# A change to a kernel

A Trainium2 kernel in raw Bass. Each change is traced through the code before it is run; then its result is given, and at the end why.

## The inputs

From the reference program:

~~~python
kernel_name = 'mk_gnn_ffn_d1_gnn_r64_75e456'
~~~

The reference program's inputs, by name, type and shape:

~~~text
x: float32 [10000, 1024]
src: int32 [5000]
dst: int32 [5000]
L0_gnn_rms_w: float32 [1024]
L0_gnn_W_down: float32 [1024, 256]
L0_gnn_Wl: float32 [256, 256]
L0_gnn_Wr: float32 [256, 256]
L0_gnn_att: float32 [4, 64]
L0_gnn_W_up: float32 [256, 1024]
L0_ffn_expert_tokens: float32 [8, 1024]
L0_ffn_W1: float32 [8, 1024, 64]
L0_ffn_b1: float32 [8, 64]
L0_ffn_W2: float32 [8, 64, 64]
L0_ffn_b2: float32 [8, 64]
L0_ffn_W3: float32 [8, 64, 1024]
L0_ffn_b3: float32 [8, 1024]
~~~

## The kernel

This version passes the check below. Parts that the changes do not touch are left out, as marked.

~~~python
from contextlib import ExitStack
import concourse.bass as bass
from concourse import mybir
N, D = 10000, 1024
E = 5000
HID, H = 256, 4
HD = HID // H
NE, EH = 8, 64
P, J = 125, 4
G = P * J
NG = N // G
KD = D // 128
KH = HID // 128
MF = NE * EH // 128
HALF = 512
# ... lines 16 to 19 left out
CB = 4
NB = NC // CB
SPLIT = 112
LN_EPS, RMS_EPS = 1e-5, 1e-6
SLOPE = 0.2
TABLE = N + E // 2
CPG = NC // NG
MAPW = 100
NAX = 3
NROW = NG * J
# ... lines 30 to 36 left out
NT = (N + NE * (NE - 1) // 2 * (TT - 1)) // TT
NX, NI, AHEAD = 8, 16, 5
NCX, NSM = 6, 8
# ... lines 40 to 49 left out
def wait(engine, sem, value):
    if isinstance(value, int) and value <= 0:
        return
    engine.wait_ge(sem, value)
def build(nc, x, src, dst, rms_w, w_down, wl, wr, att, w_up, tok, w1, b1, w2, b2, w3, b3, out):
    ctx = ExitStack()
    with ctx:
        origin = (nc.sbuf_base + 31) // 32 * 32
        def put(name, shape, dt, at):
            return nc.alloc_sbuf_tensor_at(name, shape, dt, offset=origin + at)
        def run_of(at, *items):
            made = []
            for name, shape, dt in items:
                made.append(put(name, shape, dt, at))
                size = 2 if dt == BF16 else 4
                for n in shape[1:]:
                    size *= n
                at += (size + 31) // 32 * 32
            return (*made, at)
        def sem(name):
            return ctx.enter_context(nc.semaphore(name))
        psum = ctx.enter_context(nc.psum_tensor("psum", [128, 8 * HALF], F32))
# ... lines 72 to 74 left out
        rows_x1 = nc.dram_tensor("rows_x1", [N, D], F32)
        lists = nc.dram_tensor("lists", [(PAIRS + 1) * CAP, CARD], I32)
        att_bc, stat, mv, var, rstd, nbias, at_wr = run_of(
            0,
            ("att_bc", [P, HID], F32), ("stat", [P, J, 12], F32), ("mv", [P, 2, J, 2], F32),
            ("var", [P, 2, J], F32), ("rstd", [P, 2, J], F32), ("nbias", [P, 2, J], F32))
        (wr_hi, wr_lo, tok_c, s0, neg_half, rmsw, tie, pair_mask,
         tri, not_before, ones, base, bcap, summing, m2, from_idx, cards, score, rank, sel, slot,
         t_col, dup_mask, dup_rest, scat_idx, row_of_edge, idx_now, row_now, atb) = run_of(
            at_wr,
            ("wr_hi", [128, KH, HID], F32R), ("wr_lo", [128, KH, HID], F32R), ("tok_c", [128, KD, NE], F32),
            ("s0", [P, NG, J, NE], F32), ("neg_half", [P, J], F32), ("rmsw", [128, KD], F32),
# ... lines 87 to 89 left out
            ("from_idx", [128, NG, J], I32), ("cards", [P, NG, J, CARD], I32),
# ... lines 91 to 94 left out
        (dst_col, dst_next_col, src_idx, dst_idx, trash, last_of_chunk, eq_last, earlier,
         pe_pair, pexp, flags, through, chunk_flags, at0) = run_of(
# ... lines 97 to 102 left out
        (beats, ties, onehot, steps, slot_f, edges_end) = run_of(
# ... lines 104 to 106 left out
        (gl1, h1_hi, h1_lo, gl2, gl2_hi, gl2_lo, sel_st, routed_end) = run_of(
# ... lines 108 to 111 left out
        xn1, xn_end = run_of(routed_end, ("xn1", [128, D], F32))
        idx_in = put("idx_in", [128, NI, NS, CARD], I32, edges_end)
        cards_f, idx_in_f = cards[:, :, :, :].bitcast(F32), idx_in[:, :, :, :].bitcast(F32)
        (ident, b3_hl, sel_t, b1p, b2p, b_raw, tile_tab, at1) = run_of(
            at0,
            ("ident", [128, 128], F32), ("b3_hl", [128, D], F32R), ("sel_t", [128, NE, NE], F32),
            ("b1p", [128, NE, NE], F32), ("b2p", [128, NE, NE], F32), ("b_raw", [128, 2, NE], F32),
            ("tile_tab", [1, 4, NT], I32))
        wup_hi, wup_lo, w1_tab, at2 = run_of(
            at1,
            ("wup_hi", [128, KH, D], F32R), ("wup_lo", [128, KH, D], F32R),
            ("w1_tab", [128, NE, 2, KD, EH], F32R))
        wup_raw = put("wup_raw", [128, KH, D], F32, at1 + KH * D * 4)
        w1_raw = put("w1_raw", [128, NE, 2, KD, EH], F32, at1 + 2 * KH * D * 4)
        xt_hi, xt_lo, _ = run_of(at1, ("xt_hi", [128, KD, TT], F32R), ("xt_lo", [128, KD, TT], F32R))
        w2_tab, at3 = run_of(at2, ("w2_tab", [128, SLOTS, 2 * EH], F32R))
        w2_raw = put("w2_raw", [128, SLOTS, 2 * EH], F32, at2)
        (ax, axt_hi, axt_lo, ht_hi, ht_lo, trow, wdx, wdx_hi, wd_lo, wl_hi, wl_lo, wd_raw, wlr_raw, a_end) = run_of(
            at2,
            ("ax", [P, NAX, J * D], F32),
            ("axt_hi", [128, 4, J * P], F32R), ("axt_lo", [128, 4, J * P], F32R),
            ("ht_hi", [128, 2, KH * P], F32R), ("ht_lo", [128, 2, KH * P], F32R),
            ("trow", [P, 2, J * 2 * HID], F32), ("wdx", [128, KD, HID + NE], F32),
            ("wdx_hi", [128, KD, WX], F32R), ("wd_lo", [128, KD, HID], F32R),
            ("wl_hi", [128, KH, HID], F32R), ("wl_lo", [128, KH, HID], F32R),
            ("wd_raw", [128, KD, HID], F32), ("wlr_raw", [128, KH, 2 * HID], F32))
        idx_rows, idx_f, own_rows, sentinel, setup_end = run_of(
            at1,
            ("idx_rows", [2 * NC, 3, P + 1], I32), ("idx_f", [2 * NC, 3, P + 1], F32),
            ("own_rows", [MAPW, N // MAPW], I32), ("sentinel", [128, SENT], I32))
        assert setup_end <= at1 + KH * D * 4
        tok_rows = put("tok_rows", [NE, D], F32, at1 + 2 * KH * D * 4)
        before_raw, ones_raw, rest_raw, bcap_i, p_i, b3_hi, b3_raw, late_end = run_of(
            a_end,
            ("before_raw", [P, P], F32), ("ones_raw", [128, 128], F32), ("rest_raw", [P, P], F32),
            ("bcap_i", [P, PAIRS], I32), ("p_i", [P, 1], I32), ("b3_hi", [2 * NE, D], F32R),
            ("b3_raw", [2 * NE, D], F32))
        pad = put("pad", [128, PADW], F32, at2)
        xls, xld, dst_row, at4 = run_of(
            at2, ("xls", [128, NC, HV], F32), ("xld", [P, NC, HID], F32), ("dst_row", [P + 1, E], I32))
        td, msg, at5 = run_of(
            at4, ("td", [128, TD, CG, 2 * HID], F32), ("msg", [P, 2, 2, CG, HID], F32))
        zmat, _ = run_of(at5, ("zmat", [P, NC, NC], F32))
        wup_t, _ = run_of(at5, ("wup_t", [128, 2, 2, HID], F32))
        hd_hi, hd_lo, b_end = run_of(
            at5 + NC * NC * 4, ("hd_hi", [128, 2, KH * P], F32R), ("hd_lo", [128, 2, KH * P], F32R))
        max_t, seg, tips, tip_row, carried, carried_t, _ = run_of(
            at4, ("max_t", [2 * NC, 2, P], F32), ("seg", [2 * NC, 2, 2, P], F32), ("tips", [2 * NC, 2, 2], F32),
            ("tip_row", [H, 3, 2 * NC], F32), ("carried", [H, 2, 2 * NC + 1], F32), ("carried_t", [2 * NC, 2, H], F32))
        tot, rden, lsb, carry, sums_end = run_of(
            at_wr,
# ... lines 163 to 168 stand in the diff
            ("aggt_hi", [128, 2, KH, G], F32R), ("aggt_lo", [128, 2, KH, G], F32R), ("cx5", [P, J, D], F32))
        at_cx0 = (nc.sbuf_usable_end - origin - J * D * 4) // 32 * 32
        at_cx1 = at_cx0 - J * D * 4
        cx = [put("cx0", [P, J, D], F32, at_cx0), put("cx1", [P, J, D], F32, at_cx1),
              put("cx2", [P, J, D], F32, at4 - J * D * 4), cx3, cx4, cx5]
        xb, xn0, w3_raw, w3_hi, w3_lo, st_w1, st_w2, r_end = run_of(
            at3,
            ("xb", [128, NX, NS, D], F32), ("xn0", [128, D], F32), ("w3_raw", [128, N3, D], F32), ("w3_hi", [128, 2, D], F32R),
            ("w3_lo", [128, 2, D], F32R),
            ("st_w1", [128, 2, 2, KD, 128], F32R), ("st_w2", [128, 2, 2, 128], F32R))
        xn = [xn0, xn1]
        assert c_end <= at4 - J * D * 4 and smat_end <= at_cx0 and edges_end + NI * NS * CARD * 4 <= at0 and xn_end <= at0, (c_end, at_cx0, edges_end, xn_end, at0)
        assert origin + max(late_end, b_end, r_end) <= nc.sbuf_usable_end, (a_end, b_end, r_end, nc.sbuf_usable_end - origin)
        consts = sem("consts")
        raw_idx, raw_small, raw_wa, raw_wlr, raw_wup = (
            sem("raw_idx"), sem("raw_small"), sem("raw_wa"), sem("raw_wlr"), sem("raw_wup"))
        raw_w1, w1_hi = sem("raw_w1"), sem("w1_hi")
        raw_dst_row, raw_w2 = sem("raw_dst_row"), sem("raw_w2")
        setup_v, setup_t, setup_p = sem("setup_v"), sem("setup_t"), sem("setup_p")
        first_loaded = [sem(f"first_loaded{j}") for j in range(J)]
        ax_loaded = [sem(f"ax_loaded{b}") for b in range(NAX)]
        a_bn, a_aggr, a_var, a_rstd = sem("a_bn"), sem("a_aggr"), sem("a_var"), sem("a_rstd")
        a_tp, a_hi, a_lo, a_mm = sem("a_tp"), sem("a_hi"), sem("a_lo"), sem("a_mm")
        a_hev, a_s0, a_ht, a_hhi, a_hlo = sem("a_hev"), sem("a_s0"), sem("a_ht"), sem("a_hhi"), sem("a_hlo")
        a_lr, a_xev = sem("a_lr"), sem("a_xev")
        wd_sums, wd_centred, wd_ready = sem("wd_sums"), sem("wd_centred"), sem("wd_ready")
        t_stored = [sem("t_stored0"), sem("t_stored1")]
        gathered = [sem(f"gathered{t}") for t in range(TD)]
        b_split_s = sem("b_split_s")
        b_xld, b_leak, b_mul, b_red = sem("b_xld"), sem("b_leak"), sem("b_mul"), sem("b_red")
        b_max, b_max_t, b_seg, b_tip, b_carried, b_back, b_exp = (
            sem("b_max"), sem("b_max_t"), sem("b_seg"), sem("b_tip"), sem("b_carried"), sem("b_back"), sem("b_exp"))
        b_zsel, b_v, b_l, b_lsb = sem("b_zsel"), sem("b_v"), sem("b_l"), sem("b_lsb")
        b_sb, b_num, b_den, b_self, b_out = sem("b_sb"), sem("b_num"), sem("b_den"), sem("b_self"), sem("b_out")
        wd_split, wlr_split, b_flags = sem("wd_split"), sem("wlr_split"), sem("b_flags")
        b_slope = sem("b_slope")
        b_ht, b_hhi, b_hlo, b_xr = sem("b_ht"), sem("b_hhi"), sem("b_hlo"), sem("b_xr")
        b_mask, carry_put, up_ready = sem("b_mask"), sem("carry_put"), sem("up_ready")
        map_copied, map_put, map_loaded = sem("map_copied"), sem("map_put"), sem("map_loaded")
        rows_stored = sem("rows_stored")
        tok_loaded, tok_tp, tok_split = sem("tok_loaded"), sem("tok_tp"), sem("tok_split")
        sent_put = sem("sent_put")
        wupt_tp, wupt_cp, m2_mm = sem("wupt_tp"), sem("wupt_cp"), sem("m2_mm")
        cx_loaded = [sem(f"cx_loaded{b}") for b in range(NCX)]
        x1_put = [sem(f"x1_put{b}") for b in range(3)]
# ... lines 214 to 216 left out
        c_atp, c_ahi, c_alo, c_scm, c_up, c_upv = (
            sem("c_atp"), sem("c_ahi"), sem("c_alo"), sem("c_scm"), sem("c_up"), sem("c_upv"))
        c_bn, c_aggr, c_var, c_rstd, c_nb = sem("c_bn"), sem("c_aggr"), sem("c_var"), sem("c_rstd"), sem("c_nb")
# ... lines 220 to 255 left out
        def wup_piece(n):
            k, cols = n // 2, slice(HALF * (n % 2), HALF * (n % 2 + 1))
# ... lines 258 to 260 left out
        def x1_stores(b):
            return 32 * ((NG - b + 2) // 3 + (b == (NG - 1) % 3))
# ... lines 263 to 268 left out
        T_STORED = [32 * (NG // 2), 32 * (NG // 2) + 32]
# ... lines 270 to 273 left out
        def _(sp):
            def load_x(g):
                wait(sp, a_tp, 2 * J * (g - NAX + 1))
                wait(sp, a_bn, 2 * J * (g - NAX + 1))
                for rows in (slice(0, SPLIT), slice(SPLIT, P)):
                    sp.dma_start(ax[rows, g % NAX, :], x_g[g, rows, :]).then_inc(ax_loaded[g % NAX], 16)
            def first_rows(j):
                for rows in (slice(0, SPLIT), slice(SPLIT, P)):
                    sp.dma_start(ax[rows, 0, D * j:D * (j + 1)], x_g[0, rows, D * j:D * (j + 1)]
                                 ).then_inc(first_loaded[j], 16)
            def store_table(g, halves):
                n = J // halves
                for half in range(halves):
                    sp.wait_ge(a_hev, J * g + n * (half + 1))
                    sp.wait_ge(a_xev, J * g + n * (half + 1))
                    columns = slice(2 * HID * n * half, 2 * HID * n * (half + 1))
                    for rows in (slice(0, SPLIT), slice(SPLIT, P)):
                        sp.dma_start(t_g[g, rows, columns], trow[rows, g % 2, columns]).then_inc(t_stored[g % 2], 16)
# ... lines 292 to 320 left out
            sp.dma_start(pad[P:128, 0:NAX * J * D].rearrange("p (a d) -> p a d", d=D),
                         b3_hl[P:128, :].bitcast(F32).unsqueeze(1).broadcast_to([128 - P, NAX * J, D])
# ... lines 323 to 327 left out
            for g in range(NG):
                if g >= 1:
                    store_table(g - 1, 1)
                if g + NAX < NG:
# ... lines 332 to 338 left out
            store_table(NG - 1, 2)
# ... lines 340 to 349 left out
            def store_rows(b, par):
                sp.wait_ge(b_out, b + 1)
                for rows in (slice(0, SPLIT), slice(SPLIT, P)):
# ... lines 353 to 358 left out
            def store_x1(g, columns):
                sp.wait_ge(c_upv, 8 * g + 2 * columns.stop)
                b = g % NCX
                for rows in (slice(0, SPLIT), slice(SPLIT, P)):
                    sp.dma_start(x1_g[g, rows, D * columns.start:D * columns.stop],
                                 cx[b][rows, columns, :].rearrange("p j d -> p (j d)")).then_inc(x1_put[g % 3], 16)
            for g in range(NG):
                if g < NG - 1:
                    store_x1(g, slice(0, J))
                else:
                    store_x1(g, slice(0, J // 2))
                    store_x1(g, slice(J // 2, J))
# ... lines 371 to 398 left out
            for par in range(2):
                sp.wait_ge(list_put[par], 16 * J * (NG // 2))
# ... lines 401 to 422 left out
        def _(pool):
# ... lines 424 to 442 left out
            def late_consts():
# ... lines 444 to 449 left out
                pool.iota(cards[:, :, :, 0], [[G, NG], [1, J]], base=0, channel_multiplier=J)
# ... lines 451 to 465 left out
            def rstd_a(g):
                pool.wait_ge(a_var, g + 1)
                wait(pool, a_hev, J * (g - 1))
                pool.tensor_tensor(rstd[:, g % 2, :], var[:, g % 2, :], neg_half[:, :], ALU.pow).then_inc(a_rstd, 1)
# ... lines 470 to 492 left out
            for g in range(NG):
                put_map(g)
                if g + 3 < NG:
# ... lines 496 to 524 left out
            def rstd_c(g, columns, at):
                pool.wait_ge(c_var, at)
                pool.tensor_tensor(cards_f[:, g, columns, 1], var[:, g % 2, columns], neg_half[:, columns], ALU.pow
                                   ).then_inc(c_rstd, 1)
            def enlist(g, first=0, past=J):
                pool.wait_ge(c_slot, g + 1)
                pool.wait_ge(c_nb, g + 1 if past < J or g < NG - 1 else NG + 1)
                if g == 0:
                    pool.wait_ge(sent_put, 16 * (CARD * (PAIRS + 1) * CAP // (128 * SENT)))
                for j in range(first, past):
# ... lines 535 to 545 left out
            for g in range(NG):
                if g >= 1:
                    rstd_c(g - 1, slice(0, J), g)
                if g + 2 < NG:
# ... lines 550 to 554 left out
            rstd_c(NG - 1, slice(0, J // 2), NG)
            enlist(NG - 1, 0, J // 2)
            rstd_c(NG - 1, slice(J // 2, J), NG + 1)
            enlist(NG - 1, J // 2, J)
# ... lines 559 to 597 left out
        def _(act):
            def high(n):
                act.wait_ge(a_tp, n + 1)
                wait(act, a_mm, n - 3)
                act.activation(axt_hi[:, n % 4, :], T_A[n % 3][:, 0:J * P], ACT.Copy).then_inc(a_hi, 1)
            def own_part(i):
                return (i // J) % 2, slice(2 * HID * (i % J) + HID, 2 * HID * (i % J + 1))
            def left_part(i):
                return (i // J) % 2, slice(2 * HID * (i % J), 2 * HID * (i % J) + HID)
            def scale_rows(i):
# ... lines 608 to 612 left out
                par, columns = own_part(i)
                act.activation(trow[:, par, columns], H_A[i % 2][0:P, 0:HID], ACT.Copy,
                               scale=rstd[:, g % 2, i % J:i % J + 1]).then_inc(a_hev, 1)
            def high_h(i):
                act.wait_ge(a_ht, i + 1)
                wait(act, a_lr, i - 1)
                act.activation(ht_hi[:, i % 2, :], HT_A[:, 0:KH * P], ACT.Copy).then_inc(a_hhi, 1)
            def empty_left(i):
                act.wait_ge(a_lr, i + 1)
                par, columns = left_part(i)
                act.activation(trow[:, par, columns], X_A[i % 2][0:P, 0:HID], ACT.Copy).then_inc(a_xev, 1)
            def high_w1(k):
                act.wait_ge(raw_w1, 16 * KD)
                hi, _, raw = w1_piece(k)
                act.activation(hi, raw, ACT.Copy).then_inc(w1_hi, 1)
            act.wait_ge(tok_tp, 1)
            act.activation(wdx[:, :, HID:HID + NE], X_A[0][:, 0:KD * NE].rearrange("p (k e) -> p k e", e=NE), ACT.Copy
# ... lines 630 to 632 left out
            for half in range(2):
                ks = slice(KD // 2 * half, KD // 2 * (half + 1))
                act.wait_ge(wd_centred, half + 1)
                act.activation(wdx_hi[:, ks, 0:HID + NE], wdx[:, ks, :], ACT.Copy).then_inc(wd_split, 1)
            act.wait_ge(raw_wlr, 16 * 2)
            act.activation(wl_hi[:, :, :], wlr_raw[:, :, 0:HID], ACT.Copy).then_inc(wlr_split, 1)
            for i in range(NROW):
# ... lines 640 to 650 left out
                if i == 0:
                    act.wait_ge(wlr_split, 2)
                    act.activation(wr_hi[:, :, :], wlr_raw[:, :, HID:2 * HID], ACT.Copy).then_inc(wlr_split, 1)
            high_h(NROW - 1)
            empty_left(NROW - 1)
            def split_piece(b):
# ... lines 657 to 660 left out
                act.activation(hi, raw, ACT.Copy).then_inc(b_split_s, 1)
            def turned_up(n):
                act.wait_ge(wupt_tp, n + 1)
                wait(act, m2_mm, n - 1)
                act.activation(wup_t[:, n % 2, :, :].rearrange("p k h -> p (k h)"), TU, ACT.Copy).then_inc(wupt_cp, 1)
            def slope(b):
# ... lines 667 to 669 left out
                act.activation(msg[:, t % 2, :, :, :], messages(t % 2), ACT.Copy, scale=SLOPE).then_inc(b_slope, 1)
            def high_d(c):
                act.wait_ge(b_ht, c + 1)
                wait(act, b_xr, c - 1)
                act.activation(hd_hi[:, c % 2, :], HTD[c % 2][:, 0:KH * P], ACT.Copy
                               ).then_inc(b_hhi, 1)
            def body_b(b, t):
                if 0 <= b - WS0 < 2 * KH:
                    split_piece(b)
                wait_gathered(act, b, t)
                act.activation(xld[:, bass.ds(CG * b, CG), :], td[0:P, t, :, 0:HID], ACT.Copy).then_inc(b_xld, 1)
                for q in range(CG):
                    high_d(CG * b + q)
                if 0 <= b - WP0 < 4:
                    turned_up(b - WP0)
                if b >= 1:
                    slope(b - 1)
            batches_of_gathers(act, body_b)
            slope(NBG - 1)
            act.wait_ge(b_max, 5)
            act.activation(pexp[:, :, :, :], pe_pair[:, :, :, :], ACT.Exp).then_inc(b_exp, 1)
            act.wait_ge(b_exp, 1)
            def weigh_own(b):
                for q in range(CB):
                    for h in range(H):
                        piece = xld[:, bass.ds(CB * b + q, 1), HD * h:HD * (h + 1)].rearrange("p c d -> p (c d)")
                        last = act.activation(piece, piece, ACT.Copy,
                                              scale=pexp[:, 1, h, bass.ds(CB * b + q, 1)])
                last.then_inc(b_self, 1)
            def load_cx(g):
                for rows in (slice(0, SPLIT), slice(SPLIT, P)):
                    act.dma_start(cx[g % NCX][rows, :, :].rearrange("p j d -> p (j d)"), x_g[g, rows, :]).then_inc(cx_loaded[g % NCX], 16)
            with act.Fori(0, 6) as b:
                weigh_own(b)
            act.wait_ge(b_lsb, 2)
            load_cx(0)
            with act.Fori(6, NB) as b:
                weigh_own(b)
            act.wait_ge(rows_stored, 32 * NB)
            act.wait_ge(agg_loaded[0], 16 * J)
            load_cx(1)
            def split_agg(g):
                for m in range(KH):
# ... lines 713 to 731 stand in the diff
                wait(act, r_tp, 4 * t)
                for s in range(NS):
                    act.activation(xn[s][:, :], xb[:, b, s, :], ACT.Identity, bias=idx_in_f[:, t % NI, s, 2:3],
                                   scale=idx_in_f[:, t % NI, s, 1:2]).then_inc(r_xn, 1)
            def high_r(t, q):
                act.wait_ge(r_tp, 4 * t + q + 1)
                wait(act, r_h1, 4 * (t - 1) + q + 1)
                act.activation(xt_hi[:, 2 * q:2 * q + 2, :].rearrange("p k n -> p (k n)"), T_R[q % 2], ACT.Copy
                               ).then_inc(r_hi, 1)
            def gelu_1(t, pair):
                act.wait_ge(r_h1, 4 * (t + 1))
                wait(act, r_h1lo, t)
                act.activation(gl1[:, :], H1[:, 0:TT], ACT.Gelu, bias=b1_of(pair)).then_inc(r_g1, 1)
                act.wait_ge(r_g1, t + 1)
                wait(act, r_h2, t)
                act.activation(h1_hi[:, :], gl1[:, :], ACT.Copy).then_inc(r_h1hi, 1)
            def gelu_2(t, pair):
                act.wait_ge(r_h2, t + 1)
                wait(act, r_y, 4 * (t - 1))
                act.activation(gl2[:, t % 2, :], H2[:, 0:TT], ACT.Gelu, bias=b2_of(pair)).then_inc(r_g2, 1)
                act.wait_ge(r_g2, t + 1)
                act.activation(gl2_hi[:, t % 2, :], gl2[:, t % 2, :], ACT.Copy).then_inc(r_g2hi, 1)
            def high_w3(t):
                act.wait_ge(w3_in, 32 * (t + 1))
                wait(act, r_y, 4 * (t - 1))
                act.activation(w3_hi[:, t % 2, :], w3_raw[:, t % N3, :], ACT.Copy).then_inc(r_w3hi, 1)
            def b1_of(pair):
                return b1p[:, :, :].rearrange("p i j -> p (i j)")[:, bass.ds(pair, 1)]
            def b2_of(pair):
                return b2p[:, :, :].rearrange("p i j -> p (i j)")[:, bass.ds(pair, 1)]
            def choose(t, pair):
                wait(act, r_y, 4 * (t - 1))
                act.activation(sel_st[:, t % 2, :],
                               sel_t[:, :, :].rearrange("p i j -> p (i j)")[:, bass.ds(pair, 1)].broadcast_to([128, 128]),
                               ACT.Copy).then_inc(r_sel, 1)
            def pair_of(t):
                return act.value_load(tile_tab[0:1, 3, t:t + 1], min_val=0, max_val=PAIRS - 1)
            act.wait_ge(r_tab, 1)
            for b in range(3):
                act.wait_ge(x1_put[b], x1_stores(b))
# ... lines 772 to 788 left out
        def _(dve):
            def bn(g, par, piece, src_tile, done):
                j, n = piece // 2, piece % 2
                dve.bn_stats(stat[:, j, 6 * n:6 * n + 6],
                             src_tile[:, HALF * n:HALF * (n + 1)]).then_inc(done, 1)
            def moments(g, par, bn_sem, aggr_sem, var_sem, scale, shift, first=0, past=J, more=0):
                dve.wait_ge(bn_sem, 8 * g + 2 * past)
                dve.sem_inc(turns, 1)
                for j in range(first, past):
                    last = dve.bn_aggr(mv[:, par, j, :], stat[:, j, :])
                last.then_inc(aggr_sem, 1)
                dve.wait_ge(aggr_sem, g + 1 + more)
                dve.tensor_scalar(var[:, par, first:past], mv[:, par, first:past, 1], scale, shift, ALU.mult, ALU.add
                                  ).then_inc(var_sem, 1)
            def bn_a(g, piece):
# ... lines 804 to 809 left out
                bn(g, g % 2, piece, ax[:, g % NAX, D * (piece // 2):D * (piece // 2 + 1)], a_bn)
            def moments_a(g):
                wait(dve, a_rstd, g - 1)
                moments(g, g % 2, a_bn, a_aggr, a_var, 1.0 + RMS_EPS, LN_EPS * RMS_EPS)
# ... lines 814 to 821 left out
            def score_part(i):
                dve.wait_ge(a_hev, i + 1)
                dve.tensor_reduce(s0[:, i // J, i % J, :],
                                  H_A[i % 2][0:P, HID:HID + 2 * NE].rearrange("p (v e) -> p e v", v=2),
                                  AX.X, ALU.add).then_inc(a_s0, 1)
# ... lines 827 to 831 left out
            dve.tensor_tensor(summing[:, :], ident[:, 0:NE], ident[:, NE:2 * NE], ALU.add)
            dve.wait_ge(raw_wa, 16 * 2)
            for k in range(KD):
                last = dve.tensor_scalar(wdx[:, k, 0:HID], wd_raw[:, k, :], rmsw[:, k:k + 1], None, ALU.mult)
# ... lines 836 to 843 left out
            for half in range(2):
                ks = slice(KD // 2 * half, KD // 2 * (half + 1))
                dve.scalar_tensor_tensor(wdx[:, ks, :],
                                         X_A[1][:, 0:HID + NE].unsqueeze(1).broadcast_to([128, KD // 2, HID + NE]),
                                         -1.0 / D, wdx[:, ks, :], ALU.mult, ALU.add).then_inc(wd_centred, 1)
            for half in range(2):
                ks = slice(KD // 2 * half, KD // 2 * (half + 1))
# ... lines 851 to 858 left out
            def indices_setup():
                dve.wait_ge(setup_t, 1)
                dve.wait_ge(setup_p, 2)
                dve.tensor_scalar(src_idx[0:P, :], turned_idx[0:P, 0, :], 2.0, None, ALU.mult)
# ... lines 863 to 871 left out
                dve.tensor_scalar(flags[:, :, :], flags[:, :, :], FAR, None, ALU.mult)
                dve.tensor_tensor(dst_next_col[:, :], dst_next_col[:, :], dst_col[0:P, :],
                                  ALU.is_equal).then_inc(setup_v, 1)
                dve.tensor_scalar(eq_last[:, :], dst_col[0:P, :], -1.0, trash[:, 0:1], ALU.mult, ALU.add
                                  ).then_inc(setup_v, 1)
                dve.wait_ge(setup_v, 7)
                dve.tensor_tensor(dst_next_col[:, :], dst_next_col[:, :], eq_last[:, :],
                                  ALU.mult).then_inc(setup_v, 1)
                dve.wait_ge(setup_v, 8)
                dve.tensor_tensor(scat_idx[:, :], dst_col[0:P, :], dst_next_col[:, :], ALU.add
                                  ).then_inc(setup_v, 1)
            def late_setup(k):
# ... lines 884 to 891 left out
                elif k == 4:
# ... lines 893 to 896 left out
                    dve.tensor_scalar(dup_rest[:, :], dup_mask[:, :], -1.0, 1.0, ALU.mult, ALU.add
# ... lines 898 to 903 left out
                    dve.tensor_scalar(base[:, :], bcap_i[:, :], ident[0:P, 0:1], None, ALU.mult)
                elif k == 5:
# ... lines 906 to 908 left out
                    dve.tensor_tensor(sel_t[:, :, :], summing[:, :].unsqueeze(2).broadcast_to([128, NE, NE]),
                                      summing[:, :].unsqueeze(1).broadcast_to([128, NE, NE]), ALU.add)
# ... lines 911 to 914 left out
                elif k == 6:
                    dve.wait_ge(setup_v, 11)
                    dve.tensor_scalar(b3_raw[:, :], b3_raw[:, :], dup_rest[:, 0:1], None, ALU.mult
                                      ).then_inc(setup_v, 1)
                elif k == 7:
                    dve.wait_ge(setup_v, 12)
                    dve.scalar_tensor_tensor(b3_hl[0:2 * NE, :], b3_hi[:, :].bitcast(F32), dup_mask[:, 0:1],
                                             b3_raw[:, :], ALU.mult, ALU.add).then_inc(setup_v, 1)
            for i in range(NROW):
# ... lines 924 to 928 left out
                if g + 1 < NG:
# ... lines 930 to 933 left out
                if g + 1 < NG:
# ... lines 935 to 968 left out
            def sum_scores(b):
# ... lines 970 to 975 left out
                dve.tensor_tensor(rows, rows, att_bc[:, :].unsqueeze(1).broadcast_to([P, 2 * CG, HID]),
                                  ALU.mult).then_inc(b_mul, 1)
                dve.wait_ge(b_mul, b + 1)
                for kind in range(2):
                    dve.tensor_reduce(
                        pe_pair[:, kind, :, bass.ds(CG * b, CG)].rearrange("p h c -> p c h"),
                        msg[:, par, kind, :, :].rearrange("p c (h d) -> p c h d", h=H),
                        AX.X, ALU.add).then_inc(b_red, 1)
# ... lines 984 to 1001 left out
            for q in range(2):
                dve.wait_ge(b_max, q + 2)
                dve.tensor_tensor_scan(seg[:, 0, q, :], flags[:, 0, :], max_t[:, q, :], FAR, ALU.add, ALU.max
                                       ).then_inc(b_seg, 1)
                dve.tensor_tensor_scan(seg[:, 1, q, ::-1], flags[:, 1, ::-1], max_t[:, q, ::-1], FAR, ALU.add,
# ... lines 1007 to 1016 left out
            dve.tensor_tensor_scan(carried[:, 0, 1:2 * NC + 1], tip_row[:, 1, :], tip_row[:, 0, :], FAR,
                                   ALU.add, ALU.max)
            dve.tensor_tensor_scan(carried[:, 1, 0:2 * NC][:, ::-1], tip_row[:, 2, ::-1], tip_row[:, 0, ::-1], FAR,
                                   ALU.add, ALU.max).then_inc(b_tip, 1)
# ... lines 1021 to 1024 left out
            for way in range(2):
                for q in range(2):
                    dve.scalar_tensor_tensor(seg[:, way, q, :], through[:, way, :],
                                             carried_t[:, way, 2 * way + q:2 * way + q + 1], seg[:, way, q, :],
                                             ALU.add, ALU.max).then_inc(b_carried, 1)
# ... lines 1030 to 1034 left out
            dve.scalar_tensor_tensor(earlier[:, 1:NC], dst_row[0:NC, P - 1:E - P:P], last_of_chunk[:, 0:1],
                                     earlier[:, 1:NC], ALU.is_equal, ALU.mult).then_inc(b_mask, 1)
# ... lines 1037 to 1047 left out
            def weigh(b):
                rows = xls[0:P, bass.ds(CB * b, CB), 0:HID].rearrange("p c (h d) -> p c h d", h=H)
                dve.tensor_tensor(rows, rows,
                                  pexp[:, 0, :, bass.ds(CB * b, CB)].rearrange("p h c -> p c h").unsqueeze(3)
                                  .broadcast_to([P, CB, H, HD]), ALU.mult).then_inc(b_v, 1)
# ... lines 1053 to 1057 left out
                                  dst_col[:, CB * b:CB * (b + 1)].unsqueeze(2).broadcast_to([P + 1, CB, P]),
                                  ALU.is_equal).then_inc(b_sb, 1)
            for b in range(NSM):
                same_segment(b)
            dve.wait_ge(b_l, 1)
            dve.tensor_copy(lsb[:, :], bank[3][0:NC, 0:HV]).then_inc(b_lsb, 1)
            dve.wait_ge(b_l, 2)
            dve.tensor_copy(carry[:, :], bank[4][0:NC, 0:HV]).then_inc(b_lsb, 1)
            def finish(b, par):
                sums = psum[0:P, 4 * HALF * par:4 * HALF * (par + 1)].rearrange("p (q n) -> p q n", q=CB)
                own = pexp[:, 1, :, bass.ds(CB * b, CB)].rearrange("p h c -> p c h")
                rows = xld[:, bass.ds(CB * b, CB), :]
                by_head = rows.rearrange("p q (h d) -> p q h d", h=H)
                dve.wait_ge(b_num, b + 1)
                dve.scalar_tensor_tensor(tot[:, :, :], sums[:, :, HID:HV], 1e-16, own, ALU.add, ALU.add
                                         ).then_inc(b_den, 1)
                dve.wait_ge(b_self, b + 1)
                dve.tensor_tensor(rows, sums[:, :, 0:HID], rows, ALU.add).then_inc(b_den, 1)
                dve.wait_ge(b_den, 3 * b + 1)
                dve.reciprocal(rden[:, :, :], tot[:, :, :]).then_inc(b_den, 1)
                if isinstance(b, int) and b + NSM < NB:
                    same_segment(b + NSM)
                dve.wait_ge(b_den, 3 * b + 3)
                dve.tensor_tensor(by_head, by_head, rden[:, :, :].unsqueeze(3).broadcast_to([P, CB, H, HD]),
                                  ALU.mult).then_inc(b_out, 1)
            for par in range(2):
                finish(par, par)
            with dve.Fori(1, NB // 2 - 1) as i:
                for par in range(2):
                    finish(2 * i + par, par)
            for par in range(2):
                finish(NB - 2 + par, par)
            dve.wait_ge(rows_stored, 32 * NB)
            def low_agg(g, m):
                dve.wait_ge(c_ahi, KH * g + m + 1)
                dve.tensor_tensor(aggt_lo[:, g % 2, m, :], T_C[m][:, 0:G], aggt_hi[:, g % 2, m, :].bitcast(F32),
                                  ALU.subtract).then_inc(c_alo, 1)
            def residual(g, u):
                j, n = u // 2, u % 2
                if u == 0:
                    dve.wait_ge(cx_loaded[g % NCX], 32 * (g // NCX + 1))
# ... lines 1099 to 1113 stand in the diff
                dve.wait_ge(c_scm, g + 1)
                both = SC[0:P, 0:J * 2 * NE].rearrange("p (j v e) -> p j v e", j=J, v=2)
                dve.tensor_tensor(score[:, :, :], s0[:, g, :, :], both[:, :, 0, :], ALU.add).then_inc(c_half, 1)
                dve.wait_ge(c_half, g + 1)
                dve.tensor_tensor(score[:, :, :], score[:, :, :], both[:, :, 1, :], ALU.add).then_inc(c_score, 1)
            def greater(g):
                dve.wait_ge(c_score, g + 1)
                dve.tensor_tensor(beats[:, :, :, :], other, own, ALU.is_gt).then_inc(c_route, 1)
            def equal(g):
                dve.tensor_tensor(ties[:, :, :, :], other, own, ALU.is_equal).then_inc(c_route, 1)
            def break_ties(g):
                dve.wait_ge(c_route, 7 * g + 2)
                dve.tensor_tensor(ties[:, :, :, :], ties[:, :, :, :],
                                  tie[:, :, :].unsqueeze(1).broadcast_to([P, J, NE, NE]), ALU.mult).then_inc(c_route, 1)
            def all_beats(g):
                dve.wait_ge(c_route, 7 * g + 3)
                dve.tensor_tensor(beats[:, :, :, :], beats[:, :, :, :], ties[:, :, :, :], ALU.add).then_inc(c_route, 1)
            def rank_of(g):
                dve.wait_ge(c_route, 7 * g + 4)
                dve.tensor_reduce(rank[:, :, :], beats[:, :, :, :], AX.X, ALU.add).then_inc(c_route, 1)
            def pick(g):
                dve.wait_ge(c_route, 7 * g + 5)
                dve.tensor_scalar(sel[:, :, :], rank[:, :, :], 2.0, None, ALU.is_lt).then_inc(c_route, 1)
            def both(g):
                dve.wait_ge(c_route, 7 * g + 6)
                dve.tensor_tensor(ties[:, :, :, :], sel[:, :, :].unsqueeze(3).broadcast_to([P, J, NE, NE]),
                                  sel[:, :, :].unsqueeze(2).broadcast_to([P, J, NE, NE]), ALU.mult).then_inc(c_route, 1)
            def bucket(g):
                dve.wait_ge(c_route, 7 * g + 7)
                wait(dve, c_rk2, g - 1)
                dve.tensor_tensor(onehot[:, g % 2, :, :].rearrange("p j (a b) -> p j a b", a=NE), ties[:, :, :, :],
                                  pair_mask[:, :, :].unsqueeze(1).broadcast_to([P, J, NE, NE]), ALU.mult
                                  ).then_inc(c_oh, 1)
            def place(g):
                dve.wait_ge(c_rk1, g + 1)
                dve.tensor_tensor(steps[:, :, :], ranks, onehot[:, g % 2, :, :].bitcast(F32), ALU.mult
                                  ).then_inc(c_prod, 1)
            def slots(g):
                dve.wait_ge(c_prod, 2 * g + 1)
                dve.tensor_reduce(slot_f[:, :], steps[:, :, :], AX.X, ALU.add).then_inc(c_prod, 1)
            def slot_numbers(g):
                dve.wait_ge(c_prod, 2 * g + 2)
                wait(dve, list_put[g % 2], 16 * J * (g // 2))
                dve.tensor_copy(slot[:, g % 2, :], slot_f[:, :]).then_inc(c_slot, 1)
            for m in range(KH):
                low_agg(0, m)
            for g in range(NG):
                more = g + 1 < NG
                sum_score(g)
                if g >= 1:
                    place(g - 1)
                residual(g, 0)
                greater(g)
                if g >= 1:
                    slots(g - 1)
# ... lines 1169 to 1187 stand in the diff
                if more:
                    low_agg(g + 1, 0)
                residual(g, 5)
# ... lines 1191 to 1210 stand in the diff
            dve.wait_ge(c_rk2, NG)
            dve.tensor_tensor(count, ranks[:, 0, :], bcap[:, :], ALU.subtract).then_inc(r_col, 1)
            dve.wait_ge(r_col, 1)
            dve.tensor_scalar(tiles_of.bitcast(I32), count, float(TT - 1), None, ALU.add).then_inc(r_col, 1)
            dve.wait_ge(r_col, 2)
            dve.tensor_scalar(below.bitcast(I32), tiles_of.bitcast(I32), 8, None, ALU.logical_shift_right
                              ).then_inc(r_col, 1)
            dve.wait_ge(r_col, 3)
            dve.tensor_copy(tiles_of, below.bitcast(I32)).then_inc(r_col, 1)
            dve.wait_ge(r_col, 4)
            dve.tensor_tensor_scan(ends, tiles_of, tiles_of, 0.0, ALU.add, ALU.max).then_inc(r_col, 1)
            dve.wait_ge(r_col, 5)
            dve.tensor_scalar(below, ends, t_col[:, 0:1], None, ALU.is_le).then_inc(r_col, 1)
            dve.wait_ge(r_col, 6)
            dve.tensor_tensor(starts, ends, below, ALU.mult)
            dve.tensor_reduce(col[:, 0:1], below, AX.X, ALU.add).then_inc(r_col, 1)
            dve.wait_ge(r_col, 7)
            dve.tensor_reduce(col[:, 1:2], starts, AX.X, ALU.max)
            dve.tensor_scalar(col[:, 2:3], col[:, 0:1], float(CAP), None, ALU.mult)
            dve.tensor_scalar(where[:, 0:1].bitcast(I32), col[:, 0:1], float(LAST_PAIR), None, ALU.min
                              ).then_inc(r_col, 1)
            dve.wait_ge(r_col, 8)
            dve.tensor_scalar(col[:, 3:4], col[:, 1:2], -1.0, t_col[:, 0:1], ALU.mult, ALU.add)
            dve.tensor_scalar(where[:, 1:2].bitcast(I32), where[:, 0:1].bitcast(I32), 3, None, ALU.logical_shift_right)
            dve.tensor_scalar(where[:, 2:3].bitcast(I32), where[:, 0:1].bitcast(I32), 7, None, ALU.bitwise_and)
            dve.tensor_copy(col[:, 7:8], where[:, 0:1].bitcast(I32)).then_inc(r_col, 1)
            dve.wait_ge(r_col, 9)
            dve.tensor_scalar(col[:, 3:4], col[:, 3:4], float(CAP // TT - 1), float(TT), ALU.min, ALU.mult)
            dve.tensor_copy(col[:, 5:6], where[:, 1:2].bitcast(I32))
            dve.tensor_copy(col[:, 8:9], where[:, 2:3].bitcast(I32)).then_inc(r_col, 1)
            dve.wait_ge(r_col, 10)
            dve.tensor_tensor(col[:, 4:5], col[:, 2:3], col[:, 3:4], ALU.add)
            dve.tensor_scalar(col[:, 6:7], col[:, 8:9], -1.0, None, ALU.add).then_inc(r_col, 1)
            dve.wait_ge(r_row, 1)
            dve.tensor_copy(tile_tab[:, :, :], SC[0:1, 0:4 * 128].rearrange("a (q t) -> a q t", q=4)[:, :, 0:NT]
                            ).then_inc(r_tab, 1)
            def low_r(t, q):
                dve.wait_ge(r_hi, 4 * t + q + 1)
                dve.tensor_tensor(xt_lo[:, 2 * q:2 * q + 2, :].rearrange("p k n -> p (k n)"), T_R[q % 2],
                                  xt_hi[:, 2 * q:2 * q + 2, :].rearrange("p k n -> p (k n)").bitcast(F32),
                                  ALU.subtract).then_inc(r_lo, 1)
# ... lines 1252 to 1255 left out
            def result(t, u):
# ... lines 1257 to 1259 left out
                dve.scalar_tensor_tensor(piece, Y[u], 0.5, piece, ALU.mult, ALU.add).then_inc(r_res, 1)
# ... lines 1261 to 1290 left out
            for t in range(NT):
                more = t + 1 < NT
                low_r(t, 2)
                low_r(t, 3)
                if more:
# ... lines 1296 to 1302 left out
                if more:
# ... lines 1304 to 1313 left out
        def _(pe):
# ... lines 1315 to 1324 left out
            def turn(n):
# ... lines 1326 to 1332 left out
                for k in range(4):
                    at = D * j + 128 * (4 * half + k)
                    last = pe.transpose(T_A[n % 3][:, P * k:P * (k + 1)], ax[:, g % NAX, at:at + 128], ident[0:P, 0:P])
                last.then_inc(a_tp, 1)
            def down(i, half):
# ... lines 1338 to 1345 left out
                for k in range(4 * half, 4 * half + 4):
                    at = slice(P * (k % 4), P * (k % 4 + 1))
# ... lines 1348 to 1360 left out
            def left(i):
# ... lines 1362 to 1367 left out
                for m in range(KH):
                    rows = slice(P * m, P * (m + 1))
# ... lines 1370 to 1422 left out
            def add_rows(b, t):
# ... lines 1424 to 1440 left out
                for q in range(CG):
# ... lines 1442 to 1445 left out
                    for kind in range(2):
                        for m in range(KH):
                            rows = slice(P * m, P * (m + 1))
# ... lines 1449 to 1459 left out
            for n, columns in enumerate((tips[:, :, :].rearrange("p a q -> p (a q)"), chunk_flags[:, 0, :],
                                         chunk_flags[:, 1, :])):
                last = pe.transpose(bank[2][0:H, 2 * NC * n:2 * NC * (n + 1)], columns, ident[0:2 * NC, 0:2 * NC])
# ... lines 1463 to 1499 left out
            def scores(g):
                pe.wait_ge(c_alo, KH * (g + 1))
                wait(pe, c_score, g)
                for j in range(J):
                    rows = slice(P * j, P * (j + 1))
# ... lines 1505 to 1510 left out
            def up(g, u):
                wait(pe, c_upv, 8 * g + u - 3)
                j, n = u // 2, u % 2
                for m in range(KH):
                    rows, cols = slice(P * j, P * (j + 1)), slice(HALF * n, HALF * (n + 1))
# ... lines 1516 to 1518 left out
            def count(columns, weights, j, g):
                width = columns.stop - columns.start
                return pe.matmul(ranks[:, columns, :], weights[0:P, 0:P],
                                 onehot[:, g % 2, j:j + 1, :].broadcast_to([P, width, PAIRS]),
                                 start=False, stop=False, skip_group_check=True)
            def ranks_in(g):
                pe.wait_ge(c_oh, g + 1)
                pe.matmul(ranks, tri[:, 0:P], onehot[:, g % 2, :, :], start=False, stop=False, skip_group_check=True)
                for j in range(J - 1):
                    last = count(slice(j + 1, J), ones, j, g)
                last.then_inc(c_rk1, 1)
            def ranks_past(g):
# ... lines 1531 to 1533 left out
                for j in range(1, J):
                    last = count(slice(0, j), ones, j, g)
# ... lines 1536 to 1540 left out
            for g in range(NG):
# ... lines 1542 to 1548 left out
                if g + 1 < NG:
# ... lines 1550 to 1554 left out
                if g == NG - 1:
# ... lines 1556 to 1561 left out
            ranks_past(NG - 1)
# ... lines 1563 to 1591 left out
            def down(t, u):
# ... lines 1593 to 1598 left out
                rows, cols = slice(128 * s, 128 * (s + 1)), slice(HALF * n, HALF * (n + 1))
# ... lines 1600 to 1626 left out
def kernel(**inputs):
# ... lines 1628 to 1636 left out
    args.append(nc.dram_tensor("out_0", (N, D), F32, kind="ExternalOutput").ap())
# ... lines 1638 to 1640 left out
~~~

## The check

Each version is built for the chip and then run in the instruction-level simulator with its race detector on. The run must end, and the outputs must be finite and agree with the reference within bounds. A version can fail by a data race, a semaphore race, a deadlock, NaN or inf, wrong values, a read of memory that it has not written, or a refusal by the build. The simulator fills memory that was never written with NaN and refuses most reads of bytes that still belong to an earlier tile. The race detector takes semaphore waits and drains, with what follows from them, as order. Queue order serves between TensorE's matmuls and transposes, except in the row-tile case below; on another engine it does not order a compute instruction's write after an earlier compute instruction's read, whatever the distance. It also counts as data races, when nothing orders them, two engines on one PSUM bank and 32-partition quadrant, reads included; two matmuls from different row tiles of one tiling mode into one bank and quadrant; and two Pool instructions in which different Q7 cores both read or both write the same 16 partitions, the cores being counted from each operand's start partition. A wait on an engine's compute instruction covers its earlier compute instructions. Most reads of SBUF or PSUM bytes last written under another tensor's name are refused, padding included.

## Change 1, to the kernel above

~~~diff
--- before.py
+++ after.py
@@ -163,6 +163,7 @@
             ("tot", [P, CB, H], F32), ("rden", [P, CB, H], F32), ("lsb", [NC, HV], F32), ("carry", [NC, HV], F32))
         smat, smat_end = run_of(at4, ("smat", [P + 1, NSM, CB, P], F32))
         assert sums_end <= at_wr + 2 * KH * HID * 4
+        unused = put("unused", [P, D], F32, at4)
         cx3, cx4, agg, aggt_hi, aggt_lo, cx5, c_end = run_of(
             at3,
             ("cx3", [P, J, D], F32), ("cx4", [P, J, D], F32), ("agg", [128, 2, J, HID], F32),
@@ -713,19 +714,32 @@
                     act.wait_ge(c_atp, KH * g + m + 1)
                     wait(act, c_up, 8 * (g - 1))
                     act.activation(aggt_hi[:, g % 2, m, :], T_C[m][:, 0:G], ACT.Copy).then_inc(c_ahi, 1)
+            def row_stats(g, j):
+                n, row, sums = J * g + j, cx[g % NCX][:, j, :], stat[:, g % 2, :]
+                act.wait_ge(c_upv, 8 * g + 2 * j + 2)
+                wait(act, c_nb, g - 1)
+                act.activation(unused[:, :], row, ACT.Copy, accum_out=sums[:, j:j + 1]).then_inc(c_aggr, 1)
+                act.wait_ge(c_aggr, 2 * n + 1)
+                act.activation(sums[:, J + j:J + j + 1], sums[:, j:j + 1], ACT.Copy, scale=-1.0 / D).then_inc(c_aggr, 1)
+                act.wait_ge(c_aggr, 2 * n + 2)
+                act.activation(unused[:, :], row, ACT.Square, bias=sums[:, J + j:J + j + 1],
+                               accum_out=sums[:, 2 * J + j:2 * J + j + 1]).then_inc(c_bn, 1)
             split_agg(0)
             for g in range(2, NCX):
                 load_cx(g)
             for g in range(NG):
+                row_stats(g, 0)
                 if g + 1 < NG:
                     split_agg(g + 1)
                 if 2 <= g and g + NCX - 2 < NG:
                     act.wait_ge(x1_put[(g - 2) % 3], 32 * ((g - 2) // 3 + 1))
-                    act.wait_ge(c_bn, 8 * (g - 1))
+                    act.wait_ge(c_bn, J * (g - 1))
                     load_cx(g + NCX - 2)
                 if g == S0:
                     act.wait_ge(raw_w2, 16 * 2)
                     act.activation(w2_tab[:, :, 0:EH], w2_raw[:, :, EH:2 * EH], ACT.Copy).then_inc(w2_hi, 1)
+                for j in range(1, J):
+                    row_stats(g, j)
             def norm_r(t):
                 b = t % NX
                 act.wait_ge(rows_in[t % NR], 32 * (t // NR + 1))
@@ -1099,15 +1113,14 @@
                 dve.wait_ge(c_up, 8 * g + u + 1)
                 piece = cx[g % NCX][:, j, HALF * n:HALF * (n + 1)]
                 dve.tensor_tensor(piece, piece, UP[u % 4][0:P, :], ALU.add).then_inc(c_upv, 1)
-            def bn_c(g, u):
-                if u == 0:
-                    wait(dve, c_aggr, g)
-                dve.wait_ge(c_upv, 8 * g + u + 1)
-                bn(g, g % 2, u, cx[g % NCX][:, u // 2, :], c_bn)
+            def variance_c(g, first=0, past=J):
+                dve.wait_ge(c_bn, J * g + past)
+                dve.tensor_scalar(var[:, g % 2, first:past], stat[:, g % 2, 2 * J + first:2 * J + past], 1.0 / D, LN_EPS,
+                                  ALU.mult, ALU.add).then_inc(c_var, 1)
             def bias_c(g, columns, at):
                 dve.wait_ge(c_rstd, at)
-                dve.scalar_tensor_tensor(cards_f[:, g, columns, 2], mv[:, g % 2, columns, 0], -1.0,
-                                         cards_f[:, g, columns, 1], ALU.mult, ALU.mult).then_inc(c_nb, 1)
+                dve.tensor_tensor(cards_f[:, g, columns, 2], stat[:, g % 2, J + columns.start:J + columns.stop],
+                                  cards_f[:, g, columns, 1], ALU.mult).then_inc(c_nb, 1)
             own = score[:, :, :].unsqueeze(3).broadcast_to([P, J, NE, NE])
             other = score[:, :, :].unsqueeze(2).broadcast_to([P, J, NE, NE])
             def sum_score(g):
@@ -1169,19 +1182,15 @@
                 residual(g, 1)
                 equal(g)
                 if g >= 1:
-                    bias_c(g - 1, slice(0, J), g)
                     slot_numbers(g - 1)
-                bn_c(g, 0)
+                    variance_c(g - 1)
                 break_ties(g)
-                bn_c(g, 1)
                 residual(g, 2)
                 all_beats(g)
                 residual(g, 3)
-                bn_c(g, 2)
                 rank_of(g)
-                bn_c(g, 3)
-                if not more:
-                    moments(g, g % 2, c_bn, c_aggr, c_var, 1.0, LN_EPS, 0, J // 2)
+                if g >= 1:
+                    bias_c(g - 1, slice(0, J), g)
                 pick(g)
                 residual(g, 4)
                 both(g)
@@ -1191,20 +1200,16 @@
                 bucket(g)
                 if more:
                     low_agg(g + 1, 1)
-                for u in range(4, 6):
-                    bn_c(g, u)
                 if not more:
-                    bias_c(g, slice(0, J // 2), NG)
-                if not more:
+                    variance_c(g, 0, J // 2)
                     place(g)
                     slots(g)
                     slot_numbers(g)
                 for u in range(6, 8):
                     residual(g, u)
-                    bn_c(g, u)
-                if more:
-                    moments(g, g % 2, c_bn, c_aggr, c_var, 1.0, LN_EPS)
-            moments(NG - 1, (NG - 1) % 2, c_bn, c_aggr, c_var, 1.0, LN_EPS, J // 2, J, 1)
+                    if u == 6 and not more:
+                        bias_c(g, slice(0, J // 2), NG)
+            variance_c(NG - 1, J // 2, J)
             bias_c(NG - 1, slice(J // 2, J), NG + 1)
             count, tiles_of, ends, below = (beats[:, n, :, :].rearrange("p a b -> p (a b)") for n in range(4))
             starts, where, col = (ties[:, n, :, :].rearrange("p a b -> p (a b)") for n in range(3))
~~~

### Trace

1. The hunks, in order.
- SBUF: adds `unused` [P, D] F32 at `at4`, 4096 bytes per partition.
- ACT: adds `row_stats(g, j)`. It reads `cx[g % NCX]`, writes `unused` and `stat[:, g % 2, :]`, and increments `c_aggr` (twice) and `c_bn` (once) per row. The `c_bn` wait before `load_cx` becomes `J * (g - 1)`.
- DVE: `bn_c` gives way to `variance_c`, and `bias_c` reads `stat` instead of `mv`.
- DVE loop: `bn_c` and `moments` calls go, `bias_c(g - 1)` moves after `rank_of`, and the last group is handled in two halves.

2. Shapes. `stat` is [P, 4, 12]. `stat[:, g % 2, :]` has 12 columns: 0-3 sums, 4-7 negative means, 8-11 squared deviations. `variance_c` reads 8+first to 8+past and `bias_c` reads 4+start to 4+stop. Both match. The bias is a [P, 1] operand, and the ScalarE page of the Trainium skill gives ACTIVATE scale, bias and an accumulator output. Square of (x - mean), times 1/D plus LN_EPS, is the right variance.

3. Are the same-row reads ordered? Row n waits `c_aggr` 2n+1 before the scaled copy and 2n+2 before Square. For g=0, j=0 these are 1 and 2; for g=19, j=3, n=79, they are 159 and 160. All increments of `c_aggr` are now on ACT, two per row, so the numbers fit.

4. Is the `stat` reuse ordered? `row_stats(g)` waits `c_nb` >= g-1. `bias_c(g-2)` makes it g-1, so the reader of that parity has finished. At g=2 it waits for 1; at g=19, for 18. `var[g % 2]` is rewritten after `bias_c(g-2)` waited for `c_rstd`, hence after the Pool read. Closed.

5. Could DVE and ACT wait on each other? At g=0 ACT needs `c_upv` 2, given by residuals 0 and 1, and then runs `split_agg(1)`. DVE's `low_agg(1, 0)` follows residual 4, so ACT's need is already met. Rows 1 to 3 need `c_upv` 4, 6, 8. Residual 5 follows `low_agg(g+1, 0)`, which needs only the split already issued. At g=1 `variance_c(0)` waits `c_bn` 4, and the four rows of group 0 need nothing of group 1. No cycle.

6. The last group. `variance_c(19, 0, 2)` waits `c_bn` 78, whose rows need `c_upv` 156, given by residual 3. It makes `c_var` 20, `rstd_c` answers, and `bias_c` waits `c_rstd` 20. The second half waits `c_bn` 80 and makes `c_var` 21. These match the printed Pool waits NG and NG+1.

7. The `load_cx` wait. At g=2, `J * (g - 1)` is 4, so group 0 is fully read before buffer 0 is refilled; at g=15 it is 56, through group 13. The `x1_put` wait remains.

8. Where does `unused` lie, and what else lives there? `cx2` ends exactly at `at4`. `cx1` starts at `at_cx1`, which is `usable_end - origin - 32768` rounded. The asserts compare `smat_end` with `at_cx0` only, and none bounds `unused` against `cx1`. From `smat_end <= at_cx0`, with smat 8 * 4 * 125 * 4 = 16000 bytes, follows only `at_cx1 >= at4 - 384`. The sum has to be formed.

9. From `at0` up. `at1` adds 512 + 4096 + 256 * 3 + 64 + tile_tab. TT is 256 by the shift of 8, so NT = 66 and tile_tab is 1056 bytes; total 6496. `at2` adds 8192 * 2 + 32768 = 49152. `at4` adds xls 40 * 260 * 4 = 41600, xld 40960, dst_row 20000. Hence `at4 = at0 + 158208` and `unused` ends at `at0 + 162304`. The SBUF page puts usable space near 208 KiB, 212992 bytes, which gives `at_cx1` near 180224. Disjointness needs `at0 <= 17920`.

10. What is `at0`? Several lines are left out, so shapes are taken from uses. `at_wr` is 1024+192+64+32+32+32 = 1376. The next run has wr 4096, tok_c 256, s0 2560, neg_half and rmsw 64, two masks 512, tri/not_before/ones 1536, base and bcap 512, from_idx 320, cards 1280 with four words, score/rank/sel 384, and small ones about 700. So `atb` is about 13570. The edge run has pe_pair and pexp 2560, flags and through 2048, and small columns about 1050. That gives `at0` near 19200. A second route agrees: beats, ties, onehot, steps, slot_f come to 5152 and idx_in 512, again 5664 above `atb`. With CARD of three, `at0` is still near 18900.

11. Does a printed limit contradict that? `late_end` is `at2` plus about 137300, thus near `at0 + 193000`, or 212200, just inside. So the layout is tight, and `unused`, about 177400 to 181500, runs roughly 1300 bytes into `cx1`. The passing code's ACT queue agrees: `load_cx(1)` is held until `rows_stored`, as fits a `cx1` over the smat bytes, while `load_cx(0)` goes earlier.

12. Is that overlap ordered? `load_cx(1)` is issued by ACT and signals `cx_loaded[1]`. `row_stats(0, 0)` waits `c_upv` 2, after DVE waited `cx_loaded[0]`. Nothing before it waits `cx_loaded[1]`; that wait is in `residual(1, 0)`. The DMA page says completion is known only by the full semaphore, so the DMA's write and ACT's write of the head of row j=0 are unordered. Later, `residual(1, 0)` would add onto bytes holding discarded copies, and store_x1(1) would send them out. ACT writes `unused` again during groups 1 and 7 while `cx1` is in use by DVE and SP.

13. Does `unused` meet smat itself? ACT waited `rows_stored` 32 * NB, hence every `b_out`, hence the matmuls that read smat. Closed. Consecutive rows also overwrite `unused` with no wait between them, but both writes are on ACT, whose queue the TensorE page calls strict FIFO. The overlap does not depend on it.

14. Weighing. Arithmetic, counters and progress hold. The riskiest new access is the 4096-byte write at `at4`, which no assert bounds below `cx1`. The sum puts its tail in `cx1`, against an in-flight load nothing orders. The race would be met before the stale-name read or wrong values. The doubt is the omitted declarations behind `at0`. The forecast is a data race.

Verdict before the run: it fails with a data race (chance of passing: 30 in 100).

### Result

The version read memory that it had not written, or went out of bounds.

~~~text
RuntimeError: Attempt to read data for sbuf tensor cx1_180 (id: 137) accessed memory that's potentially conflicting with
  - unused_172 (line 59, 
~~~

## Why change 1 failed

Another version passed the same check. Against the failing version:

~~~diff
--- before.py
+++ after.py
@@ -163,11 +163,11 @@
             ("tot", [P, CB, H], F32), ("rden", [P, CB, H], F32), ("lsb", [NC, HV], F32), ("carry", [NC, HV], F32))
         smat, smat_end = run_of(at4, ("smat", [P + 1, NSM, CB, P], F32))
         assert sums_end <= at_wr + 2 * KH * HID * 4
-        unused = put("unused", [P, D], F32, at4)
         cx3, cx4, agg, aggt_hi, aggt_lo, cx5, c_end = run_of(
             at3,
             ("cx3", [P, J, D], F32), ("cx4", [P, J, D], F32), ("agg", [128, 2, J, HID], F32),
             ("aggt_hi", [128, 2, KH, G], F32R), ("aggt_lo", [128, 2, KH, G], F32R), ("cx5", [P, J, D], F32))
+        unused, c_end = run_of(c_end, ("unused", [P, D], F32))
         at_cx0 = (nc.sbuf_usable_end - origin - J * D * 4) // 32 * 32
         at_cx1 = at_cx0 - J * D * 4
         cx = [put("cx0", [P, J, D], F32, at_cx0), put("cx1", [P, J, D], F32, at_cx1),
@@ -718,6 +718,7 @@
                 n, row, sums = J * g + j, cx[g % NCX][:, j, :], stat[:, g % 2, :]
                 act.wait_ge(c_upv, 8 * g + 2 * j + 2)
                 wait(act, c_nb, g - 1)
+                wait(act, c_bn, n)
                 act.activation(unused[:, :], row, ACT.Copy, accum_out=sums[:, j:j + 1]).then_inc(c_aggr, 1)
                 act.wait_ge(c_aggr, 2 * n + 1)
                 act.activation(sums[:, J + j:J + j + 1], sums[:, j:j + 1], ACT.Copy, scale=-1.0 / D).then_inc(c_aggr, 1)
~~~

The message names the pair: a read of `cx1` met bytes last written as `unused`. `put("unused", [P, D], F32, at4)` takes 4096 bytes from `at4`, and no assert keeps them below `at_cx1`. `smat_end <= at_cx0` lets `smat` run into the `cx1` region, which is safe because `load_cx(1)` waits for `rows_stored`. `unused` is written later, while `cx1` holds live rows.

Order: ACT issues `load_cx(1)`, and `row_stats(0, 0)` then writes `unused`. `split_agg(1)` follows on ACT, and `low_agg(1, 0)` waits for its `c_ahi`. So DVE reaches `residual(1, 0)`, which reads `cx[1]` in place, only after that write. This is the likely refused read, since the message names no instruction.

The repair's `run_of(c_end, ("unused", [P, D], F32))` puts the buffer after `cx5`. Because it updates `c_end`, the existing `c_end <= at4 - J * D * 4` assert keeps it below `cx2`. That cures the overlap. The other added line, `wait(act, c_bn, n)`, orders the writes of `unused` by consecutive rows; it does not separate `unused` from `cx1`. The rule about names comes from the check and the message. A chip would be harmed too (not run): by the code, discarded copies or squares replace values of x in `cx1`, and `store_x1` would send out the result.

The trace in hindsight. Steps 8 to 12 reached the real overlap, but step 14 ranked it wrongly: "The race would be met before the stale-name read". That took for granted that the unordered `load_cx(1)` would be reported first. The printed chain from `row_stats(0, 0)` through `split_agg(1)` and `low_agg(1, 0)` to `residual(1, 0)` places a write of `unused` before the `cx1` read on every schedule. Only the landing of the DMA before that write is left without a wait, and `row_stats(0, 1)` to `row_stats(0, 3)` may write again. The check's rule on bytes last written under another name therefore pointed to a refused read. The unordered DMA itself was not reported; the passing version no longer has that pair, since the two buffers are apart.

Step 13 also leaned on "strict FIFO" to dismiss the repeated writes of `unused` by consecutive rows. The race detector does not take ACT's queue order as order between two compute instructions' writes, so that closure was unsupported; whether the pair alone would fail was not run.

To carry over. When a scratch buffer is placed at a hand-chosen SBUF offset, compare its end with every buffer live during its writes, not only with existing asserts. If a wait chain places the scratch write before another name's read of the same bytes, and nothing writes them again under the reader's name in between, the stale-name refusal can come, as here, even where an unordered load also exists.
